# A change to a kernel

A Trainium2 kernel in Tile for eight cores. Each change is traced through the code before it is run; then its result is given, and at the end why.

## The inputs

From the reference program:

~~~python
kernel_name = 'mk_flamingo_gated_d1_seqx_r4_59e8da'
~~~

The reference program's inputs, by name, type and shape, before any split over the cores:

~~~text
x: bfloat16 [4, 512, 512]
fside_BxS2xS2_0: bfloat16 [4, 512, 512]
ctx_1024: bfloat16 [4, 512, 256]
g_xattn: bfloat16 [1]
g_ffn: bfloat16 [1]
L0_ffn_gate_w: bfloat16 [16, 512]
L0_ffn_w_gate: bfloat16 [16, 512, 352]
L0_ffn_w_up: bfloat16 [16, 512, 352]
L0_ffn_w_down: bfloat16 [16, 352, 512]
L0_ffn_ws_gate: bfloat16 [512, 704]
L0_ffn_ws_up: bfloat16 [512, 704]
L0_ffn_ws_down: bfloat16 [704, 512]
~~~

## The kernel

This version passes the check below. Parts that the changes do not touch are left out, as marked.

~~~python
import concourse.bass as bass
from concourse import mybir
from concourse.libnrt import ArmIdentity, get_dma_mask_from_physical
F32 = mybir.dt.float32
BF = mybir.dt.bfloat16
F16 = mybir.dt.float16
I32 = mybir.dt.int32
U32 = mybir.dt.uint32
ALU = mybir.AluOpType
AF = mybir.ActivationFunctionType
AX = mybir.AxisListType
E = mybir.EngineType
GROUPS = [list(range(8))]
CORES = ("core_a", "core_b", "hbm")
PAIRS = ("core_a", "core_b")
EPS = 1e-6
LN_EPS = 1e-5
MAGIC = 1536.0
BIG = 2048.0
ROWS = 2304
MCH = [(0, 128), (128, 128), (256, 96)]
SCH = [(0, 128), (128, 128), (256, 128), (384, 128), (512, 128), (640, 64)]
def input_shard_spec():
    return {
        "x": (PAIRS, "hbm", None),
        "fside_BxS2xS2_0": (PAIRS, None, None),
        "ctx_1024": (PAIRS, None, None),
        "L0_ffn_w_gate": (CORES, None, None),
        "L0_ffn_w_up": (CORES, None, None),
        "L0_ffn_w_down": (CORES, None, None),
    }
def kernel(tc, ins, outs):
    nc = tc.nc
    V, S, G, T = nc.vector, nc.scalar, nc.gpsimd, nc.tensor
# ... lines 35 to 37 left out
    def after(ins_, *events):
        for e in events:
            tc.add_manual_dep(
                ins_.ins, e.ins.name,
                mybir.DependencyInfo(mybir.DependencyClass.Sync, mybir.DependencyReason.DATA),
                reason="load order",
            )
        return ins_
# ... lines 46 to 53 left out
    ):
        def st(shape, dt=F32, name=None, pool=None, **k):
            return (pool or sp).tile(shape, dt, name=name, **k)
        def ps(shape, dt=F32):
            return pp.tile(shape, dt, name="ps", tag="ps")
        def fl(t):
            return t[:].rearrange("p a b -> p (a b)")
        pid = nc.partition_id()
        x_sb = st([128, 2, 512], BF, "x_sb", wp)
# ... lines 63 to 78 left out
        xg = nc.dram_tensor("xg", [2560, 528], BF)
        yp = nc.dram_tensor("yp", [ROWS, 512], BF)
        e255d = nc.dram_tensor("e255d", [16, 512], BF)
# ... lines 82 to 87 left out
        zero = st([128, 1056], BF, "zero", cp)
        V.memset(zero[:, 0:512], 0.0)
        lneps = st([128, 1], F32, "lneps", cp)
        V.memset(lneps[:], LN_EPS)
        warm = st([128, 1], F32, "warm", cp)
        def table(f):
            S.activation(warm[:], lneps[:], f)
# ... lines 95 to 104 left out
        V.tensor_scalar(out=id32[:], in0=iota_f[:], scalar1=col[:], scalar2=None, op0=ALU.is_equal)
        idb = st([128, 128], BF, "idb", cp)
# ... lines 107 to 109 left out
        hot = fp.tile([128, 512], F32, name="hot")
        def heat(n, cols=512):
            for _ in range(n):
                T.matmul(hot[:, 0:cols], zero[:, 0:128], zero[:, 0:cols], start=True, stop=True)
# ... lines 114 to 119 left out
        with cc_ctx as cc:
            sems = cc.sems
            def send(i, dst, src, **kind):
                return cc.remote_dma_broadcast_einops(dst, src, remote_sem=sems[i], **kind)
            def bcast(i, dst, src, **kind):
                inc = send(i, dst, src, **kind)
                return cc.wait_inc(sems[i], inc, acquire=[dst])
            def stats(src, j, mv):
                b6 = rp.tile([128, 6], F32, name="b6")
                V.bn_stats(out=b6[:], in_=src)
                V.bn_aggr(out=mv[:, j], in_=b6[:])
            def rowbc(colt, n, b=None, lo=0):
                b = b or ps([128, n, 128])
                for c in range(n):
                    T.transpose(b[:, lo + c], colt[:, lo + c:lo + c + 1].broadcast_to([128, 128]), id32[:])
                return b
# ... lines 136 to 157 left out
            def iota_part(i):
                G.tensor_scalar(out=iotaL[:, 32 * i:32 * i + 32], in0=iota_i[:, 32 * i:32 * i + 32].unsqueeze(2).broadcast_to([128, 32, 16]), scalar1=-BIG, scalar2=None, op0=ALU.add)
# ... lines 160 to 167 left out
            for j in range(2):
                stats(x_sb[:, j], j, mv)
                S.activation(sd[:, j:j + 1], mv[:, j, 1:2], AF.Sqrt, bias=lneps[:])
            pT = []
            for j in range(2):
                V.reciprocal(rs[:, j:j + 1], sd[:, j:j + 1])
                V.tensor_scalar(out=xn[:, j], in0=x_sb[:, j], scalar1=mv[:, j, 0:1], scalar2=rs[:, j:j + 1], op0=ALU.subtract, op1=ALU.mult)
                p = ps([128, 4, 128])
                for c in range(4):
                    T.transpose(p[:, c], xn[:, j, c * 128:(c + 1) * 128], id32[:])
                pT.append(p)
            heat(4)
            for c in range(2):
                S.activation(aw[:, 2 * c:2 * c + 2], w_sb[:, 2 * c:2 * c + 2], AF.Abs)
            ta = st([128, 2, 512], BF, "ta")
            V.tensor_tensor(out=ta[:, 0], in0=aw[:, 0], in1=aw[:, 1], op=ALU.max)
            V.tensor_reduce(out=amx[:, 0], in_=pT[0][:], axis=AX.X, op=ALU.max, apply_absolute_value=True)
            V.tensor_reduce(out=amx[:, 1], in_=pT[1][:], axis=AX.X, op=ALU.max, apply_absolute_value=True)
            got1 = bcast(0, amx_all[:], fl(amx), repeat="R p f -> S p R f")
            G.memset(zero[:, 512:1056], 0.0)
            iota_part(1)
            iota_part(2)
# ... lines 190 to 194 left out
            def colmax_t(t, n):
                p = ps([128, n, 128], BF)
                for c in range(n):
                    T.transpose(p[:, c], t[:, c * 128:(c + 1) * 128], idb[:])
                return p
            def colmax(p, n, name):
                m = st([128, n], F32, name + "m")
                V.tensor_reduce(out=m[:], in_=p[:], axis=AX.X, op=ALU.max, apply_absolute_value=True)
                m1 = st([128, n], F32, name + "m1")
                V.tensor_scalar(out=m1[:], in0=m[:], scalar1=EPS, scalar2=None, op0=ALU.max)
                r = st([128, n], F32, name + "r")
                V.reciprocal(r[:], m1[:])
                return r
            gwc = st([16, 512], F32, "gwc", cp)
            gsum = st([16, 1], F32, "gsum", cp)
# ... lines 210 to 212 left out
            gjunk = st([16, 512], BF, "gjunk", cp)
            S.activation(gjunk[:], gw_sb[:], AF.Copy, accum_out=gsum[:])
            pm1 = st([128, 4], F32, "pm1")
            V.tensor_reduce(out=pm1[:], in_=amx_all[:, bass.ds((pid // 2) * 2, 2)].rearrange("p r (j c) -> p c r j", c=4), axis=AX.XY, op=ALU.max)
            wr = colmax(cp_, 4, "cw")
            dwT = st([128, 2, 512], BF, "dwT")
            dp = ps([128, 2, 512], BF)
            for o in range(2):
                for c in range(4):
                    T.transpose(dp[:, o, c * 128:(c + 1) * 128], dw_sb[:, c, o * 128:(o + 1) * 128], idb[:])
            S.copy(dwT[:], dp[:])
            heat(6)
            cdm = st([128, 2], F32, "cdm")
            def cd_max(o):
                V.tensor_reduce(out=cdm[:, o:o + 1], in_=dwT[:, o], axis=AX.X, op=ALU.max, apply_absolute_value=True)
            wsg = st([128, 4, 704], BF, "wsg", wp)
            nc.sync.dma_start(out=wsg[:], in_=ins["L0_ffn_ws_gate"].rearrange("(c p) i -> p c i", p=128))
            wsu = st([128, 4, 704], BF, "wsu", wp)
            after(nc.sync.dma_start(out=wsu[:], in_=ins["L0_ffn_ws_up"].rearrange("(c p) i -> p c i", p=128)), got1)
            wg, wu, wd = [], [], []
            def load_expert(k, got=None):
                a = st([128, 4, 352], BF, f"wg{k}", wp)
                ld = nc.sync.dma_start(out=a[:], in_=ins["L0_ffn_w_gate"][k].rearrange("(c p) i -> p c i", p=128))
                if got is not None:
                    after(ld, got)
                b = st([128, 4, 352], BF, f"wu{k}", wp)
                nc.sync.dma_start(out=b[:], in_=ins["L0_ffn_w_up"][k].rearrange("(c p) i -> p c i", p=128))
                c = st([128, 3, 512], BF, f"wd{k}", wp)
                nc.sync.dma_start(out=c[:, 0:2], in_=ins["L0_ffn_w_down"][k, 0:256].rearrange("(c p) h -> p c h", p=128))
                nc.sync.dma_start(out=c[0:96, 2], in_=ins["L0_ffn_w_down"][k, 256:352])
                wg.append(a); wu.append(b); wd.append(c)
            load_expert(0)
            nc.sync.dma_start(out=xg[1024:1280].rearrange("(p j) d -> p (j d)", j=2), in_=zero[:])
            def smooth(mx, n, wr, name):
                pm = mx
                q = st([128, n], F32, name + "q")
                V.scalar_tensor_tensor(out=q[:], in0=pm[:], scalar=EPS, in1=wr[:], op0=ALU.max, op1=ALU.mult)
                s = st([128, n], F32, name + "s")
                S.activation(s[:], q[:], AF.Sqrt)
                s2 = st([128, n], F32, name + "s2")
                V.tensor_scalar(out=s2[:], in0=s[:], scalar1=EPS, scalar2=None, op0=ALU.max)
                r = st([128, n], F32, name + "r")
                V.reciprocal(r[:], s2[:])
                return s2, r
            s1, r1 = smooth(pm1, 4, wr, "sm1")
            cd_max(0)
            sb = rowbc(s1, 4)
            sb2 = rowbc(s1, 4)
            rb = rowbc(r1, 4)
            heat(6)
            sbS = st([128, 512], F32, "sbS")
            rbS = st([128, 512], F32, "rbS")
            def scales(rm, sc, inv):
                V.tensor_scalar(out=sc, in0=rm, scalar1=EPS, scalar2=1.0 / 127.0, op0=ALU.max, op1=ALU.mult)
                V.reciprocal(inv, sc)
            def rowmax(mag, row, acc, n):
                junk = rp.tile([128, n], BF, name=f"junk{n}")
                V.tensor_tensor_reduce(out=junk[:], in0=mag, in1=row, scale=1.0, scalar=0.0, op0=ALU.mult, op1=ALU.max, accum_out=acc)
            def quant(src, inv, nk, eng=None):
                q = rp.tile([128, nk * 128], F16, name=f"q{nk}{eng is V}")
                if eng is V:
                    V.tensor_scalar(out=q[:], in0=src, scalar1=inv, scalar2=MAGIC, op0=ALU.mult, op1=ALU.add)
                else:
                    S.activation(q[:], src, AF.Copy, scale=inv, bias=MAGIC)
                p = ps([128, nk, 128], F16)
                for k in range(nk):
                    T.transpose(p[:, k], q[:, k * 128:(k + 1) * 128], id16[:])
                return p
            def evac(eng, dst, p):
                if eng is S:
                    S.activation(dst, p[:], AF.Copy, bias=-MAGIC)
                else:
                    V.tensor_scalar(out=dst, in0=p[:], scalar1=-MAGIC, scalar2=None, op0=ALU.add)
            ws = st([128, 2, 512], F32, "ws")
            xs = st([128, 2, 512], F32, "xs")
# ... lines 288 to 299 left out
            def mine(t, i):
                return t[:, bass.ds(par + 2 * i, 1)].rearrange("p o d -> p (o d)")
            def w_max(i):
                rowmax(mine(aw, i), fl(sb), w1_(wm, i), 512)
            def x_max(j):
                rowmax(ax[:, j], fl(rb), w1_(xm, j), 512)
            def sc_(rm, sc):
                V.tensor_scalar(out=sc, in0=rm, scalar1=EPS, scalar2=1.0 / 127.0, op0=ALU.max, op1=ALU.mult)
            S.copy(sbS[:], fl(sb2))
# ... lines 309 to 322 left out
            p0 = quant(ws[:, 0], w1_(winv, 0), 4)
            heat(1)
            p1 = quant(ws[:, 1], w1_(winv, 1), 4)
            heat(2)
            evac(S, wqs(0), p0)
            V.reciprocal(xinv[:], xsc[:])
            evac(S, wqs(1), p1)
            for arm in tc.SwitchCoreId([E.Pool], n=128):
                me = arm.logical % 8
                to = ArmIdentity(phys[arm.logical - me + (me ^ 1)], n=128).pa
                mask = get_dma_mask_from_physical(arm.pa.phys, to.phys)
                back = get_dma_mask_from_physical(to.phys, arm.pa.phys)
                cc.remote_dma(wq[:, 1], wq[:, 0], remote_sem=sems[4], pid=to.pnc, routing_id=to.rid, dma_engine_mask=mask)
                gotp = cc.wait_inc(sems[4], bin(back).count("1"), acquire=[wq[:, 1]])
            xscb_p = rowbc(xsc, 2)
            xscb = st([128, 256], F32, "xscb")
            px1 = quant(xs[:, 1], w1_(xinv, 1), 4, V)
            heat(1)
            px0 = quant(xs[:, 0], w1_(xinv, 0), 4)
            heat(1)
            S.copy(xscb[:], fl(xscb_p))
            table(AF.Silu)
            tg = st([128, 2], F32, "tg", cp)
            S.activation(tg[:], gx_sb[:], AF.Tanh)
            evac(V, xq(1), px1)
            evac(V, xq(0), px0)
            cd_max(1)
            cdm1 = st([128, 2], F32, "cdm1")
            V.tensor_scalar(out=cdm1[:], in0=cdm[:], scalar1=EPS, scalar2=None, op0=ALU.max)
            dr = st([128, 2], F32, "dr")
            V.reciprocal(dr[:], cdm1[:])
            iota_part(3)
            G.tensor_scalar(out=gmean[:], in0=gsum[:], scalar1=1.0 / 512.0, scalar2=None, op0=ALU.mult)
            G.tensor_scalar(out=gwc[:], in0=gw_sb[:], scalar1=gmean[:], scalar2=None, op0=ALU.subtract)
            aT = st([128, 2, 256], F32, "aT")
            ama = st([128, 3], F32, "ama")
            hs = st([128, 2, 2, 256], F32, "hs")
            sg = st([128, 2, 256], F32, "sg")
            hp = {}
            for i in range(2):
                for o in range(2):
                    hp[o, i] = ps([128, 256])
                    for k in range(4):
                        T.matmul(hp[o, i][:], ints_of(o)[:, k, i * 128:(i + 1) * 128], xqT[:, k], start=(k == 0), stop=(k == 3))
            def hid(o, i):
                V.scalar_tensor_tensor(out=hs[:, o, i], in0=hp[o, i][:], scalar=w1_(scales_of(o), i), in1=xscb[:], op0=ALU.mult, op1=ALU.mult)
                if i == 0:
                    S.activation(sg[:, o], hs[:, o, 0], AF.Silu)
            def unit(o):
                V.tensor_tensor(out=aT[:, o], in0=sg[:, o], in1=hs[:, o, 1], op=ALU.mult)
            def unit_max(o):
                V.tensor_reduce(out=ama[:, o:o + 1], in_=aT[:, o], axis=AX.X, op=ALU.max, apply_absolute_value=True)
            hid(0, 0)
            hid(1, 0)
            hid(0, 1)
            unit(0)
            hid(1, 1)
            unit(1)
            unit_max(0)
            S.copy(ama[:, 2:3], ama[:, 0:1])
            unit_max(1)
            pg = ps([128, 4, 16])
            for c in range(4):
                T.transpose(pg[:, c], gwc[:, c * 128:(c + 1) * 128], id32[0:16, 0:16])
            got2 = bcast(1, ama_all[:], ama[:], repeat="R p f -> S p R f")
            xT = xs[:, 0].bitcast(BF).rearrange("p (j c q) -> p j c q", j=2, c=4)
            pxT = ps([128, 2, 4, 128], BF)
            for j in range(2):
                for c in range(4):
                    T.transpose(pxT[:, j, c], x_sb[:, j, c * 128:(c + 1) * 128], idb[:])
            table(AF.Sqrt)
            S.copy(gwT[:], pg[:])
            S.copy(xT, pxT[:])
            tmp3 = st([128, 4, 16], F32, "tmp3")
            def split3(eng, src, pieces, n):
                t = tmp3[:, 0:n]
                eng.tensor_copy(pieces[:, :, 0], src[:])
                eng.tensor_tensor(out=t, in0=src[:], in1=pieces[:, :, 0], op=ALU.subtract)
                eng.tensor_copy(pieces[:, :, 1], t)
                eng.tensor_tensor(out=pieces[:, :, 2], in0=t, in1=pieces[:, :, 1], op=ALU.subtract)
            def sum3(out_, p):
                V.tensor_reduce(out=out_[:], in_=p[:].rearrange("p a s e -> p a e s"), axis=AX.X, op=ALU.add)
            gw3 = st([128, 4, 3, 16], BF, "gw3")
            split3(G, gwT, gw3, 4)
            lgx_p = ps([128, 2, 3, 16])
            heat(11)
            fl2 = st([128, 2], F32, "fl2")
            V.scalar_tensor_tensor(out=fl2[:], in0=ama[:, 0:2], scalar=EPS, in1=dr[:], op0=ALU.max, op1=ALU.mult)
            V.tensor_scalar(out=fl2[:], in0=fl2[:], scalar1=EPS * EPS, scalar2=None, op0=ALU.max)
            load_expert(1, gotp)
            wsd = st([128, 6, 512], BF, "wsd", wp)
            after(nc.sync.dma_start(out=wsd[:, 0:5], in_=ins["L0_ffn_ws_down"][0:640].rearrange("(c p) h -> p c h", p=128)), got2)
            nc.sync.dma_start(out=wsd[0:64, 5], in_=ins["L0_ffn_ws_down"][640:704])
            yz = yp[:, :].rearrange("(q p j) d -> p q (j d)", p=128, j=2)
            def zero_rows(q0, q1):
                return nc.sync.dma_start(out=yz[:, q0:q1], in_=zero[:, 0:1024].unsqueeze(1).broadcast_to([128, q1 - q0, 1024]))
            zero_rows(0, 5)
            pair = (pid // 2) * 2 + (pid + 1) % 2
            q3 = st([128, 2], F32, "q3")
            V.tensor_tensor(out=q3[:], in0=ama_all[:, bass.ds(pair, 1), 1:3].rearrange("p o c -> p (o c)"), in1=dr[:], op=ALU.mult)
            V.tensor_tensor(out=q3[:], in0=q3[:], in1=fl2[:], op=ALU.max)
            s3 = st([128, 2], F32, "s3")
            S.activation(s3[:], q3[:], AF.Sqrt)
            r3 = st([128, 2], F32, "r3")
            V.reciprocal(r3[:], s3[:])
            asT = st([128, 2, 256], F32, "asT")
            dm = st([128, 4], F32, "dm")
            am = st([128, 2], F32, "am")
            dsc = st([128, 4], F32, "dsc")
            dinv = st([128, 4], F32, "dinv")
            asc = st([128, 2], F32, "asc")
            ainv = st([128, 2], F32, "ainv")
            dst = st([128, 4], F32, "dst")
            dqT = st([128, 2, 512], BF, "dqT")
            aqT = st([128, 2, 256], BF, "aqT")
            def ds_mul(eng, o, half):
                cs = slice(256 * half, 256 * half + 256)
                if eng is S:
                    S.activation(ws[:, o, cs], dwT[:, o, cs], AF.Copy, scale=s3[:, o:o + 1])
                else:
                    V.tensor_scalar(out=ws[:, o, cs], in0=dwT[:, o, cs], scalar1=s3[:, o:o + 1], scalar2=None, op0=ALU.mult)
            def rows(src, b):
                p = ps([128, 2, 256])
                for c in range(2):
                    for o in range(2):
                        T.transpose(p[:, c, o * 128:(o + 1) * 128], src[:, o, 256 * b + c * 128:256 * b + c * 128 + 128], id32[:])
                return p
            qd = st([128, 4, 256], F16, "qd")
            qb = ws[:, 0].bitcast(BF).rearrange("p (a b) -> p a b", a=4)
            def quant_pair(p, inv, dst_, engs, ev, at=None):
                q = [rp.tile([128, 256], F16, name=f"qd{engs[c] is V}")[:] if at is None else qd[:, at + c] for c in range(2)]
                t = ps([128, 2, 256], F16)
                for c in range(2):
                    src = p[c][:] if isinstance(p, list) else p[:, c]
                    if engs[c] is V:
                        V.tensor_scalar(out=q[c], in0=src, scalar1=w1_(inv, c), scalar2=MAGIC, op0=ALU.mult, op1=ALU.add)
                    else:
                        S.activation(q[c], src, AF.Copy, scale=w1_(inv, c), bias=MAGIC)
                    for k in range(2):
                        T.transpose(t[:, k, c * 128:(c + 1) * 128], q[c][:, k * 128:(k + 1) * 128], id16[:])
                    heat(1, 256)
                return t
            def ints(c):
                V.tensor_scalar(out=qb[:, c], in0=qd[:, c], scalar1=-MAGIC, scalar2=None, op0=ALU.add)
            def row_max(p, m):
                V.tensor_reduce(out=m, in_=p[:], axis=AX.X, op=ALU.max, apply_absolute_value=True)
            ds_mul(S, 0, 0)
            ds_mul(V, 1, 0)
# ... lines 471 to 475 left out
            pd1 = rows(ws, 1)
            pa_ = [ps([128, 256]) for j in range(2)]
            for j in range(2):
                for o in range(2):
                    T.transpose(pa_[j][:, o * 128:(o + 1) * 128], asT[:, o, j * 128:(j + 1) * 128], id32[:])
            heat(1)
            for j in range(2):
                for c in range(4):
                    T.matmul(lgx_p[:, j].rearrange("p s e -> p (s e)"), xT[:, j, c], gw3[:, c].rearrange("p s e -> p (s e)"), start=(c == 0), stop=(c == 3))
            lgx = st([128, 2, 16], F32, "lgx")
            row_max(pd0, dm[:, 0:2])
            row_max(pd1, dm[:, 2:4])
            sc_(dm[:, 0:2], dsc[:, 0:2])
            sc_(dm[:, 2:4], dsc[:, 2:4])
            V.reciprocal(dinv[:, 0:2], dsc[:, 0:2])
            V.reciprocal(dinv[:, 2:4], dsc[:, 2:4])
            G.tensor_scalar(out=dst[:], in0=dsc[:], scalar1=tg[:, 0:1], scalar2=None, op0=ALU.mult)
            for j in range(2):
                row_max(pa_[j], am[:, j:j + 1])
            dscb_p = rowbc(dst, 4)
            dscb = st([128, 512], F32, "dscb")
            te0 = quant_pair(pd0, dinv[:, 0:2], dqT[:, :, 0:256], (S, S), V, 0)
            te1 = quant_pair(pd1, dinv[:, 2:4], dqT[:, :, 256:512], (S, S), V, 2)
            sum3(lgx, lgx_p)
            sc_(am[:], asc[:])
            ints(0)
            V.reciprocal(ainv[:], asc[:])
            ints(1)
            ta_ = quant_pair(pa_, ainv, aqT[:], (S, V), V)
            S.copy(dscb[:], fl(dscb_p))
            evac(V, dqT[:, :, 0:256], te0)
            ints(2)
            ints(3)
            gs_ = st([128, 4, 16], F32, "gs_")
            gs3 = st([128, 4, 3, 16], BF, "gs3")
            gp = ps([128, 2, 3, 16])
            gq = st([128, 2, 16], F32, "gq")
            gq3 = st([128, 2, 3, 16], BF, "gq3")
            G.tensor_tensor(out=gs_[:], in0=gwT[:], in1=dst[:].unsqueeze(2).broadcast_to([128, 4, 16]), op=ALU.mult)
            split3(G, gs_, gs3, 4)
            for k in range(2):
                for c in range(4):
                    T.matmul(gp[:, k].rearrange("p s e -> p (s e)"), qb[:, c, k * 128:(k + 1) * 128], gs3[:, c].rearrange("p s e -> p (s e)"), start=(c == 0), stop=(c == 3))
            evac(V, dqT[:, :, 256:512], te1)
            evac(V, aqT[:], ta_)
            sum3(gq, gp)
            split3(V, gq, gq3, 2)
            x1 = st([128, 2, 512], F32, "x1")
            m8 = st([128, 2, 8], F32, "m8")
            i8 = st([128, 2, 8], U32, "i8")
            mv2 = st([128, 2, 2], F32, "mv2")
            sd2 = st([128, 2], F32, "sd2")
            rs2 = st([128, 2], F32, "rs2")
            nb = st([128, 2], F32, "nb")
            nrs = st([128, 2], F32, "nrs")
            xb = st([128, 2, 512], BF, "xb")
            t1 = st([128, 2, 512], F32, "t1")
            yp_ = []
            for j in range(2):
                y = ps([128, 512])
                for k in range(2):
                    T.matmul(y[:], aqT[:, k, j * 128:(j + 1) * 128], dqT[:, k], start=(k == 0), stop=(k == 1))
                yp_.append(y)
            hiT = st([128, 4, 256], BF, "hiT")
            o12 = st([128, 2, 2, 16], F32, "o12")
            own = st([128, 2, 16], F16, "own")
            lg = st([128, 2, 16], F32, "lg")
            b6 = st([128, 6], F32, "b6x")
            S.activation(t1[:, 1], yp_[1][:], AF.Copy, scale=asc[:, 1:2])
            G.tensor_tensor(out=t1[:, 1], in0=t1[:, 1], in1=dscb[:], op=ALU.mult)
            V.scalar_tensor_tensor(out=t1[:, 0], in0=yp_[0][:], scalar=asc[:, 0:1], in1=dscb[:], op0=ALU.mult, op1=ALU.mult)
            lg2 = ps([128, 2, 3, 16])
            for j in range(2):
                for k in range(2):
                    T.matmul(lg2[:, j].rearrange("p s e -> p (s e)"), aqT[:, k, j * 128:(j + 1) * 128], gq3[:, k].rearrange("p s e -> p (s e)"), start=(k == 0), stop=(k == 1))
            heat(6)
            sum3(lg, lg2)
            for j in range(2):
                V.scalar_tensor_tensor(out=lg[:, j], in0=lg[:, j], scalar=asc[:, j:j + 1], in1=lgx[:, j], op0=ALU.mult, op1=ALU.add)
            V.tensor_tensor(out=x1[:, 0], in0=t1[:, 0], in1=x_sb[:, 0], op=ALU.add)
            for j in range(2):
                V.max(out=m8[:, j], in_=lg[:, j])
            V.bn_stats(out=b6[:], in_=x1[:, 0])
            for j in range(2):
                V.max_index(out=i8[:, j], in_max=m8[:, j], in_values=lg[:, j])
            V.bn_aggr(out=mv2[:, 0], in_=b6[:])
            for e in range(2):
                V.tensor_tensor(out=o12[:, e], in0=iota_f[:, 0:16].unsqueeze(1).broadcast_to([128, 2, 16]), in1=i8[:, :, e:e + 1].broadcast_to([128, 2, 16]), op=ALU.is_equal)
            V.tensor_tensor(out=own[:], in0=o12[:, 0], in1=o12[:, 1], op=ALU.add)
            bcast(2, m_all[:], fl(own), repeat="R p f -> S p R f")
            heat(6)
            z = st([128, 2], F32, "z")
            e2 = st([128, 2, 2], F32, "e2")
            def gather_x(j):
                return send(3, xg[1280 * j:1280 * j + 1024, 0:512].rearrange("(r p) d -> r p d", r=8), xb[:, j], repeat="R p f -> S R p f", local_sem=sems[14])
            S.activation(sd2[:, 0:1], mv2[:, 0, 1:2], AF.Sqrt, bias=lneps[:])
            V.reciprocal(rs2[:, 0:1], sd2[:, 0:1])
            V.tensor_scalar(out=xb[:, 0], in0=x1[:, 0], scalar1=mv2[:, 0, 0:1], scalar2=rs2[:, 0:1], op0=ALU.subtract, op1=ALU.mult)
            inc = gather_x(0)
            V.tensor_tensor(out=x1[:, 1], in0=t1[:, 1], in1=x_sb[:, 1], op=ALU.add)
            V.bn_stats(out=b6[:], in_=x1[:, 1])
            Mk = st([128, 2, 16], F16, "Mk")
            Mkf = fl(Mk)
            cnt = st([32, 1], F16, "cnt")
            ge = st([128, 2, 16], F32, "ge")
            lo = st([128, 2, 16], F16, "lo")
            heat(5)
            R = st([128, 2, 16, 2], F16, "R")
            L = st([128, 2, 128, 16], F16, "L")
            idx = st([128, 2, 2], U32, "idx")
            row = st([128, 2, 2], U32, "row")
            spare = st([128, 2, 2], F32, "spare")
            xe = st([128, 2, 2, 528], BF, "xe")
            V.bn_aggr(out=mv2[:, 1], in_=b6[:])
            S.activation(sd2[:, 1:2], mv2[:, 1, 1:2], AF.Sqrt, bias=lneps[:])
            V.tensor_copy(Mk[:].rearrange("p k (r j) -> p k r j", j=2),
                          m_all[:].rearrange("p r (j e) -> p r j e", j=2)[:, :, :, bass.ds(pid * 2, 2)].rearrange("p r j k -> p k r j"))
            pcnt = ps([32, 1])
            T.matmul(pcnt[:], Mkf, ones[:, 0:1], start=True, stop=True)
            pos = ps([128, 2, 16])
            T.matmul(fl(pos), utri[:], Mkf, start=True, stop=False)
            T.matmul(fl(pos), nbig[:], Mkf, start=False, stop=False)
            table(AF.Exp)
            V.reciprocal(rs2[:, 1:2], sd2[:, 1:2])
            V.tensor_copy(cnt[:], pcnt[:])
            T.matmul(fl(pos), cnt[:].broadcast_to([32, 128]), ut32[:], start=False, stop=True)
            V.tensor_scalar(out=xb[:, 1], in0=x1[:, 1], scalar1=mv2[:, 1, 0:1], scalar2=rs2[:, 1:2], op0=ALU.subtract, op1=ALU.mult)
            inc += gather_x(1)
            heat(2)
            pxb = []
            for j in range(2):
                p = ps([128, 4, 128], BF)
                for c in range(4):
                    T.transpose(p[:, c], xb[:, j, c * 128:(c + 1) * 128], idb[:])
                pxb.append(p)
                heat(1)
            V.tensor_scalar(out=nrs[:], in0=rs2[:], scalar1=-1.0, scalar2=None, op0=ALU.mult)
            V.tensor_scalar(out=ge[:], in0=pos[:], scalar1=128.0 - BIG, scalar2=None, op0=ALU.is_ge)
            V.tensor_tensor(out=nb[:], in0=m8[:, :, 0], in1=nrs[:], op=ALU.mult)
            V.scalar_tensor_tensor(out=lo[:], in0=ge[:], scalar=-128.0, in1=pos[:], op0=ALU.mult, op1=ALU.add)
            G.tensor_tensor(out=R[:, :, :, 1], in0=vc[:].unsqueeze(1).broadcast_to([128, 2, 16]), in1=ge[:], op=ALU.mult)
            G.tensor_tensor(out=R[:, :, :, 0], in0=vc[:].unsqueeze(1).broadcast_to([128, 2, 16]), in1=R[:, :, :, 1], op=ALU.subtract)
            for j in range(2):
                ex = rp.tile([128, 16], F32, name="ex")
                S.activation(ex[:], lg[:, j], AF.Exp, bias=nb[:, j:j + 1], scale=rs2[:, j:j + 1], accum_out=z[:, j:j + 1])
                S.activation(e2[:, j], m8[:, j, 0:2], AF.Exp, bias=nb[:, j:j + 1], scale=rs2[:, j:j + 1])
            for j in range(2):
                S.copy(hiT[:, :, j * 128:(j + 1) * 128], pxb[j][:])
            table(AF.Silu)
            pi = [ps([128, 32, 2]) for k in range(2)]
            def slots(k, i):
                V.tensor_tensor(out=L[:, k, :, i:i + 8], in0=iotaL[:, :, i:i + 8], in1=lo[:, k, i:i + 8].unsqueeze(1).broadcast_to([128, 128, 8]), op=ALU.is_equal)
            last_gather = [None]
            def locate(k):
                for i in range(16):
                    T.matmul(pi[k][:], L[:, k, :, i], R[:, k, i].unsqueeze(1).broadcast_to([128, 32, 2]), start=(i == 0), stop=(i == 15))
            def index(k):
                V.tensor_scalar(out=idx[:, k], in0=pi[k][:, 0], scalar1=1024.0, scalar2=None, op0=ALU.add)
            def gather(k):
                for hh in range(2):
                    last_gather[0] = G.indirect_dma_start(out=xe[:, k, hh], out_offset=None, in_=xg[:, :],
                                         in_offset=bass.IndirectOffsetOnAxis(ap=idx[:, k, hh:hh + 1], axis=0))
            aS = st([128, 6, 256], BF, "aS")
            def up_mm(wt, xT, o, n):
                p = ps([128, 256])
                for k in range(4):
                    T.matmul(p[0:n], wt[:, k, o:o + n], xT[:, k], start=(k == 0), stop=(k == 3))
                return p
            def up_act(dst, pgt, put, n):
                gs = rp.tile([128, 256], F32, name="gs")
                S.activation(gs[0:n], pgt[0:n], AF.Silu)
                V.tensor_tensor(out=dst, in0=gs[0:n], in1=put[0:n], op=ALU.mult)
            def up_piece(wt_g, wt_u, xT, dst, o, n):
                up_act(dst, up_mm(wt_g, xT, o, n), up_mm(wt_u, xT, o, n), n)
            def shared(m):
                o, n = SCH[m]
                up_piece(wsg, wsu, hiT, aS[0:n, m], o, n)
            slots(0, 0)
            slots(0, 8)
            locate(0)
            rz = st([128, 2], F32, "rz")
            V.reciprocal(rz[:], z[:])
            ew = st([128, 2, 2], F32, "ew")
            w12 = st([128, 2, 2, 16], F32, "w12")
            wown = st([128, 2, 16], F16, "wown")
            V.tensor_tensor(out=ew[:], in0=e2[:], in1=rz[:].unsqueeze(2).broadcast_to([128, 2, 2]), op=ALU.mult)
            for e in range(2):
                V.tensor_tensor(out=w12[:, e], in0=o12[:, e], in1=ew[:, :, e:e + 1].broadcast_to([128, 2, 16]), op=ALU.mult)
            V.tensor_tensor(out=wown[:], in0=w12[:, 0], in1=w12[:, 1], op=ALU.add)
            slots(1, 0)
            sg0 = up_mm(wsg, hiT, 0, 128)
            index(0)
            slots(1, 8)
            su0 = up_mm(wsu, hiT, 0, 128)
            locate(1)
            inc += send(3, xg[:, 512:528].rearrange("(j q) d -> j q d", j=2)[:, 0:1024].rearrange("j (r p) d -> r p j d", r=8), wown[:].bitcast(BF), repeat="R p j f -> S R p j f")
            cc.wait_inc(sems[3], inc, acquire=[xg[:, :]])
            gather(0)
            index(1)
# ... lines 675 to 684 left out
            def turn(k, hh, eng):
                p = ps([128, 4, 128], BF)
                for c in range(4):
                    T.transpose(p[:, c], xe[:, k, hh, c * 128:(c + 1) * 128], idb[:])
                if eng is S:
                    S.copy(xeT[:, k, :, hh * 128:(hh + 1) * 128], p[:])
                else:
                    V.tensor_copy(xeT[:, k, :, hh * 128:(hh + 1) * 128], p[:])
            def slot_w(k):
                V.tensor_copy(wsl[:, k], xe[:, k, :, bass.ds(pid * 2 + 512 + k, 1)].bitcast(F16))
            def gate_up(k, m):
                o, n = MCH[m]
                up_piece(wg[k], wu[k], xeT[:, k], aE[0:n, k, m], o, n)
            def down_e(k, hh):
                p = ps([128, 512])
                for m, (o, n) in enumerate(MCH):
                    T.matmul(p[:], aE[0:n, k, m, hh * 128:(hh + 1) * 128], wd[k][0:n, m], start=(m == 0), stop=(m == 2))
                if hh:
                    S.activation(eo[:, k, 1], p[:], AF.Copy, scale=wsl[:, k, 1:2])
                else:
                    V.tensor_scalar(out=eo[:, k, 0], in0=p[:], scalar1=wsl[:, k, 0:1], scalar2=None, op0=ALU.mult)
                return p
            def scatter(k):
                prev = None
                for hh in (1, 0):
                    sc = G.indirect_dma_start(out=yp[:, :], out_offset=bass.IndirectOffsetOnAxis(ap=row[:, k, hh:hh + 1], axis=0),
                                              in_=eo[:, k, hh], in_offset=None, **({"compute_op": ALU.add} if k == 1 else {}))
                    if prev is not None:
                        tc.declare_no_dep(sc.ins, prev.ins, reason="rows of one expert are distinct")
                    prev = sc
            def half_mm(p, wt, o, n, hh):
                t = slice(hh * 128, hh * 128 + 128)
                for k in range(4):
                    T.matmul(p[0:n, t], wt[:, k, o:o + n], xeT[:, 0, k, t], start=(k == 0), stop=(k == 3))
# ... lines 719 to 774 left out
            def exchange(q):
                j, h = quarters[q]
                return send(6 + q, parts[q][:], yp[1280 * j:1280 * j + 1024, 256 * h:256 * h + 256], rearrange="R (S p) f -> S p R f", local_sem=sems[14])
            inc6 = [exchange(q) for q in range(3)] + [None]
            cc.wait_inc(sems[5], inc5, acquire=[e255d[:, :]])
            e255s = st([16, 512], BF, "e255s")
            nc.sync.dma_start(out=e255s[:], in_=e255d[:, :])
            fin = [ps([128, 256]) for q in range(4)]
            def down(q):
                j, h = quarters[q]
                cs = slice(256 * h, 256 * h + 256)
                for m, (o, n) in enumerate(SCH):
                    T.matmul(fin[q][:], aS[0:n, m, j * 128:(j + 1) * 128], wsd[0:n, m, cs], start=(m == 0), stop=False)
            def late(q):
                j, h = quarters[q]
                T.matmul(fin[q][:], wvT[:, j], e255s[:, 256 * h:256 * h + 256], start=False, stop=False)
            down(0)
            pv = ps([16, 2, 128], BF)
            for j in range(2):
                T.transpose(pv[:, j], wvb[:, j], idb[:])
# ... lines 795 to 799 left out
            def combine(q):
                j, h = quarters[q]
                cc.wait_inc(sems[6 + q], inc6[q], acquire=[parts[q][:]])
                for r in range(8):
                    T.matmul(fin[q][:], idb[:], parts[q][:, r], start=False, stop=(r == 7))
                V.scalar_tensor_tensor(out=fin_all[q][:, 0], in0=fin[q][:], scalar=tg[:, 1:2], in1=x1[:, j, 256 * h:256 * h + 256], op0=ALU.mult, op1=ALU.add)
            def deliver(qs, then=None):
                for arm in tc.SwitchCoreId([E.Pool, E.SP], n=128):
                    me = arm.logical % 8
                    base = arm.logical - me
                    dst0 = ArmIdentity(phys[base], n=128).pa
                    if then is not None and not me:
                        inc6[then] = exchange(then)
                    for q in qs:
                        j, h = quarters[q]
                        if me:
                            mask = get_dma_mask_from_physical(arm.pa.phys, dst0.phys)
                            cc.remote_dma(fin_all[q][:, me], fin_all[q][:, 0], remote_sem=sems[10 + q], pid=dst0.pnc, routing_id=dst0.rid, dma_engine_mask=mask)
                        else:
                            tot = sum(bin(get_dma_mask_from_physical(ArmIdentity(phys[base + i], n=128).pa.phys, arm.pa.phys)).count("1") for i in range(1, 8))
                            cc.wait_inc(sems[10 + q], tot, acquire=[fin_all[q][:]])
                            nc.sync.dma_start(out=out[:].rearrange("b (r j p) d -> j p (b r) d", r=2, j=2)[j, :, :, 256 * h:256 * h + 256], in_=fin_all[q][:])
                    if then is not None and me:
                        inc6[then] = exchange(then)
            combine(0)
            deliver([0], then=3)
            combine(1)
            down(3)
            late(3)
            combine(2)
            combine(3)
            deliver([1, 2, 3])
            cc.wait_inc(sems[14], 6 * G.remote_dma_broadcast_local_sem_inc, acquire_for_writing=[yp[:, :], xb[:]], block_collective=True)
~~~

## The check

Each version is built for the chip and then run in the instruction-level simulator with its race detector on. The run must end, and the outputs must be finite and agree with the reference within bounds. A version can fail by a data race, a semaphore race, a deadlock, NaN or inf, wrong values, a read of memory that it has not written, or a refusal by the build. The simulator fills memory that was never written with NaN and refuses most reads of bytes that still belong to an earlier tile. Tile gives a tile its slot at its first write; tiles of one tag take their slots in the order in which the code first writes them, while other ready work may be reordered; a deadlock over slots is found when the kernel is built.

## Change 1, to the kernel above

~~~diff
--- before.py
+++ after.py
@@ -226,9 +226,11 @@
             def cd_max(o):
                 V.tensor_reduce(out=cdm[:, o:o + 1], in_=dwT[:, o], axis=AX.X, op=ALU.max, apply_absolute_value=True)
             wsg = st([128, 4, 704], BF, "wsg", wp)
-            nc.sync.dma_start(out=wsg[:], in_=ins["L0_ffn_ws_gate"].rearrange("(c p) i -> p c i", p=128))
+            sg_in = ins["L0_ffn_ws_gate"].rearrange("(c p) i -> p c i", p=128)
+            nc.sync.dma_start(out=wsg[:, 0:2], in_=sg_in[:, 0:2])
+            after(nc.sync.dma_start(out=wsg[:, 2:4], in_=sg_in[:, 2:4]), got1)
             wsu = st([128, 4, 704], BF, "wsu", wp)
-            after(nc.sync.dma_start(out=wsu[:], in_=ins["L0_ffn_ws_up"].rearrange("(c p) i -> p c i", p=128)), got1)
+            nc.sync.dma_start(out=wsu[:], in_=ins["L0_ffn_ws_up"].rearrange("(c p) i -> p c i", p=128))
             wg, wu, wd = [], [], []
             def load_expert(k, got=None):
                 a = st([128, 4, 352], BF, f"wg{k}", wp)
@@ -242,7 +244,6 @@
                 nc.sync.dma_start(out=c[0:96, 2], in_=ins["L0_ffn_w_down"][k, 256:352])
                 wg.append(a); wu.append(b); wd.append(c)
             load_expert(0)
-            nc.sync.dma_start(out=xg[1024:1280].rearrange("(p j) d -> p (j d)", j=2), in_=zero[:])
             def smooth(mx, n, wr, name):
                 pm = mx
                 q = st([128, n], F32, name + "q")
@@ -379,7 +380,7 @@
             hid(1, 1)
             unit(1)
             unit_max(0)
-            S.copy(ama[:, 2:3], ama[:, 0:1])
+            G.tensor_copy(ama[:, 2:3], ama[:, 0:1])
             unit_max(1)
             pg = ps([128, 4, 16])
             for c in range(4):
@@ -413,6 +414,7 @@
             wsd = st([128, 6, 512], BF, "wsd", wp)
             after(nc.sync.dma_start(out=wsd[:, 0:5], in_=ins["L0_ffn_ws_down"][0:640].rearrange("(c p) h -> p c h", p=128)), got2)
             nc.sync.dma_start(out=wsd[0:64, 5], in_=ins["L0_ffn_ws_down"][640:704])
+            nc.sync.dma_start(out=xg[1024:1280].rearrange("(p j) d -> p (j d)", j=2), in_=zero[:])
             yz = yp[:, :].rearrange("(q p j) d -> p q (j d)", p=128, j=2)
             def zero_rows(q0, q1):
                 return nc.sync.dma_start(out=yz[:, q0:q1], in_=zero[:, 0:1024].unsqueeze(1).broadcast_to([128, q1 - q0, 1024]))
@@ -496,16 +498,16 @@
             dscb = st([128, 512], F32, "dscb")
             te0 = quant_pair(pd0, dinv[:, 0:2], dqT[:, :, 0:256], (S, S), V, 0)
             te1 = quant_pair(pd1, dinv[:, 2:4], dqT[:, :, 256:512], (S, S), V, 2)
+            sc_(am[:], asc[:])
             sum3(lgx, lgx_p)
-            sc_(am[:], asc[:])
+            V.reciprocal(ainv[:], asc[:])
             ints(0)
-            V.reciprocal(ainv[:], asc[:])
+            ta_ = quant_pair(pa_, ainv, aqT[:], (S, V), V)
             ints(1)
-            ta_ = quant_pair(pa_, ainv, aqT[:], (S, V), V)
-            S.copy(dscb[:], fl(dscb_p))
-            evac(V, dqT[:, :, 0:256], te0)
             ints(2)
             ints(3)
+            evac(S, dqT[:, :, 0:256], te0)
+            S.copy(dscb[:], fl(dscb_p))
             gs_ = st([128, 4, 16], F32, "gs_")
             gs3 = st([128, 4, 3, 16], BF, "gs3")
             gp = ps([128, 2, 3, 16])
@@ -549,31 +551,37 @@
                 for k in range(2):
                     T.matmul(lg2[:, j].rearrange("p s e -> p (s e)"), aqT[:, k, j * 128:(j + 1) * 128], gq3[:, k].rearrange("p s e -> p (s e)"), start=(k == 0), stop=(k == 1))
             heat(6)
+            V.tensor_tensor(out=x1[:, 0], in0=t1[:, 0], in1=x_sb[:, 0], op=ALU.add)
             sum3(lg, lg2)
-            for j in range(2):
-                V.scalar_tensor_tensor(out=lg[:, j], in0=lg[:, j], scalar=asc[:, j:j + 1], in1=lgx[:, j], op0=ALU.mult, op1=ALU.add)
-            V.tensor_tensor(out=x1[:, 0], in0=t1[:, 0], in1=x_sb[:, 0], op=ALU.add)
+            V.bn_stats(out=b6[:], in_=x1[:, 0])
+            V.scalar_tensor_tensor(out=lg[:, 0], in0=lg[:, 0], scalar=asc[:, 0:1], in1=lgx[:, 0], op0=ALU.mult, op1=ALU.add)
+            V.bn_aggr(out=mv2[:, 0], in_=b6[:])
+            V.scalar_tensor_tensor(out=lg[:, 1], in0=lg[:, 1], scalar=asc[:, 1:2], in1=lgx[:, 1], op0=ALU.mult, op1=ALU.add)
             for j in range(2):
                 V.max(out=m8[:, j], in_=lg[:, j])
-            V.bn_stats(out=b6[:], in_=x1[:, 0])
+            G.tensor_tensor(out=x1[:, 1], in0=t1[:, 1], in1=x_sb[:, 1], op=ALU.add)
+            heat(6)
+            z = st([128, 2], F32, "z")
+            e2 = st([128, 2, 2], F32, "e2")
+            def gather_x(j, lo=0, hi=512):
+                return send(3, xg[1280 * j:1280 * j + 1024, lo:hi].rearrange("(r p) d -> r p d", r=8), xb[:, j, lo:hi], repeat="R p f -> S R p f", local_sem=sems[14])
+            S.activation(sd2[:, 0:1], mv2[:, 0, 1:2], AF.Sqrt, bias=lneps[:])
+            V.reciprocal(rs2[:, 0:1], sd2[:, 0:1])
+            V.tensor_scalar(out=xb[:, 0], in0=x1[:, 0], scalar1=mv2[:, 0, 0:1], scalar2=rs2[:, 0:1], op0=ALU.subtract, op1=ALU.mult)
+            inc = gather_x(0, 0, 256)
             for j in range(2):
                 V.max_index(out=i8[:, j], in_max=m8[:, j], in_values=lg[:, j])
-            V.bn_aggr(out=mv2[:, 0], in_=b6[:])
             for e in range(2):
                 V.tensor_tensor(out=o12[:, e], in0=iota_f[:, 0:16].unsqueeze(1).broadcast_to([128, 2, 16]), in1=i8[:, :, e:e + 1].broadcast_to([128, 2, 16]), op=ALU.is_equal)
             V.tensor_tensor(out=own[:], in0=o12[:, 0], in1=o12[:, 1], op=ALU.add)
             bcast(2, m_all[:], fl(own), repeat="R p f -> S p R f")
-            heat(6)
-            z = st([128, 2], F32, "z")
-            e2 = st([128, 2, 2], F32, "e2")
-            def gather_x(j):
-                return send(3, xg[1280 * j:1280 * j + 1024, 0:512].rearrange("(r p) d -> r p d", r=8), xb[:, j], repeat="R p f -> S R p f", local_sem=sems[14])
-            S.activation(sd2[:, 0:1], mv2[:, 0, 1:2], AF.Sqrt, bias=lneps[:])
-            V.reciprocal(rs2[:, 0:1], sd2[:, 0:1])
-            V.tensor_scalar(out=xb[:, 0], in0=x1[:, 0], scalar1=mv2[:, 0, 0:1], scalar2=rs2[:, 0:1], op0=ALU.subtract, op1=ALU.mult)
-            inc = gather_x(0)
-            V.tensor_tensor(out=x1[:, 1], in0=t1[:, 1], in1=x_sb[:, 1], op=ALU.add)
-            V.bn_stats(out=b6[:], in_=x1[:, 1])
+            inc += gather_x(0, 256, 512)
+            sum1 = st([128, 2], F32, "sum1")
+            nmean = st([128, 1], F32, "nmean")
+            S.activation(t1[:, 1], x1[:, 1], AF.Copy, accum_out=sum1[:, 0:1])
+            S.activation(nmean[:], sum1[:, 0:1], AF.Copy, scale=-1.0 / 512.0)
+            S.activation(t1[:, 1], x1[:, 1], AF.Square, bias=nmean[:], accum_out=sum1[:, 1:2])
+            S.activation(sd2[:, 1:2], sum1[:, 1:2], AF.Sqrt, bias=lneps[:], scale=1.0 / 512.0)
             Mk = st([128, 2, 16], F16, "Mk")
             Mkf = fl(Mk)
             cnt = st([32, 1], F16, "cnt")
@@ -586,8 +594,19 @@
             row = st([128, 2, 2], U32, "row")
             spare = st([128, 2, 2], F32, "spare")
             xe = st([128, 2, 2, 528], BF, "xe")
-            V.bn_aggr(out=mv2[:, 1], in_=b6[:])
-            S.activation(sd2[:, 1:2], mv2[:, 1, 1:2], AF.Sqrt, bias=lneps[:])
+            table(AF.Exp)
+            V.reciprocal(rs2[:, 1:2], sd2[:, 1:2])
+            V.tensor_scalar(out=xb[:, 1], in0=x1[:, 1], scalar1=nmean[:], scalar2=rs2[:, 1:2], op0=ALU.add, op1=ALU.mult)
+            inc += gather_x(1)
+            heat(2)
+            pxb = []
+            for j in range(2):
+                p = ps([128, 4, 128], BF)
+                for c in range(4):
+                    T.transpose(p[:, c], xb[:, j, c * 128:(c + 1) * 128], idb[:])
+                pxb.append(p)
+                heat(1)
+            V.tensor_scalar(out=nrs[:], in0=rs2[:], scalar1=-1.0, scalar2=None, op0=ALU.mult)
             V.tensor_copy(Mk[:].rearrange("p k (r j) -> p k r j", j=2),
                           m_all[:].rearrange("p r (j e) -> p r j e", j=2)[:, :, :, bass.ds(pid * 2, 2)].rearrange("p r j k -> p k r j"))
             pcnt = ps([32, 1])
@@ -595,23 +614,10 @@
             pos = ps([128, 2, 16])
             T.matmul(fl(pos), utri[:], Mkf, start=True, stop=False)
             T.matmul(fl(pos), nbig[:], Mkf, start=False, stop=False)
-            table(AF.Exp)
-            V.reciprocal(rs2[:, 1:2], sd2[:, 1:2])
+            V.tensor_tensor(out=nb[:], in0=m8[:, :, 0], in1=nrs[:], op=ALU.mult)
             V.tensor_copy(cnt[:], pcnt[:])
             T.matmul(fl(pos), cnt[:].broadcast_to([32, 128]), ut32[:], start=False, stop=True)
-            V.tensor_scalar(out=xb[:, 1], in0=x1[:, 1], scalar1=mv2[:, 1, 0:1], scalar2=rs2[:, 1:2], op0=ALU.subtract, op1=ALU.mult)
-            inc += gather_x(1)
-            heat(2)
-            pxb = []
-            for j in range(2):
-                p = ps([128, 4, 128], BF)
-                for c in range(4):
-                    T.transpose(p[:, c], xb[:, j, c * 128:(c + 1) * 128], idb[:])
-                pxb.append(p)
-                heat(1)
-            V.tensor_scalar(out=nrs[:], in0=rs2[:], scalar1=-1.0, scalar2=None, op0=ALU.mult)
             V.tensor_scalar(out=ge[:], in0=pos[:], scalar1=128.0 - BIG, scalar2=None, op0=ALU.is_ge)
-            V.tensor_tensor(out=nb[:], in0=m8[:, :, 0], in1=nrs[:], op=ALU.mult)
             V.scalar_tensor_tensor(out=lo[:], in0=ge[:], scalar=-128.0, in1=pos[:], op0=ALU.mult, op1=ALU.add)
             G.tensor_tensor(out=R[:, :, :, 1], in0=vc[:].unsqueeze(1).broadcast_to([128, 2, 16]), in1=ge[:], op=ALU.mult)
             G.tensor_tensor(out=R[:, :, :, 0], in0=vc[:].unsqueeze(1).broadcast_to([128, 2, 16]), in1=R[:, :, :, 1], op=ALU.subtract)
@@ -829,4 +835,4 @@
             combine(2)
             combine(3)
             deliver([1, 2, 3])
-            cc.wait_inc(sems[14], 6 * G.remote_dma_broadcast_local_sem_inc, acquire_for_writing=[yp[:, :], xb[:]], block_collective=True)
+            cc.wait_inc(sems[14], 7 * G.remote_dma_broadcast_local_sem_inc, acquire_for_writing=[yp[:, :], xb[:]], block_collective=True)
~~~

### Trace

1. Hunks in order.
   - Load: `wsg` becomes two DMAs, and the `got1` dependency moves from `wsu` to `wsg[:, 2:4]`.
   - The zero DMA to `xg[1024:1280]` moves from behind `load_expert(0)` to behind the `wsd` loads.
   - `ama[:, 2:3]` is copied by GpSimd, not ScalarE.
   - Down quantization: `sc_(am)`, `ainv` and `ta_` move up. `te0` is evacuated by ScalarE, and `dscb` is copied after it.
   - Norm: block 0's statistics move up, in among the `lg` work. `x1[:, 1]` moves to GpSimd. `gather_x` takes a column range, and block 0 goes out in two halves around `bcast(2)`. Block 1's statistics move to ScalarE with new tiles `sum1`, `nmean`.
   - Order: `xb[:, 1]`, its send and the `pxb` transposes come before `Mk`, `pcnt`, `pos` on tag "ps".
   - Final wait: `sems[14]` goes from 6 to 7 increments.

2. Weight loads. `sg_in` is `p c i` with c = 4. The slices `0:2` and `2:4` match `wsg[:, 0:2]` and `wsg[:, 2:4]`, and the union is the whole tile. Does dropping `got1` from `wsu` expose anything? `wsu` is an input load into a fresh tile, read only by `up_mm` matmuls that depend on it. `got1` is already defined at `got1 = bcast(0, ...)`. It is a Pool wait on other cores' sends, and each core issues its own send 0 without needing `wsg`, so no cycle forms.

3. The late zero DMA. `zero[:]` is complete: columns 0:512 by `V.memset`, 512:1056 by `G.memset(zero[:, 512:1056], 0.0)`, both earlier in the code. Could it collide with remote writes? `gather_x(0, ...)` writes rows 0..1023 and `gather_x(1)` rows 1280..2303. The weight send takes q in 0..1023 of each 1280-row half, the same rows. Rows 1024..1279 are touched only locally. The reader is `indirect_dma_start(... in_=xg[:, :])`, which comes later in the code, so the read-after-write on `xg` gets a semaphore. `cc.wait_inc(sems[3], inc, acquire=[xg[:, :]])` also spans those rows. The order does not lean on queue position.

4. `G.tensor_copy(ama[:, 2:3], ama[:, 0:1])`: both operands are SBUF fp32, legal for GpSimd. The source is written by `unit_max(0)` just above, and `unit_max(1)` writes the disjoint column 1. `bcast(1, ama_all[:], ama[:], ...)` is now a Pool-issued DMA reading Pool-written bytes. The Trainium skill warns that consecutive Pool instructions are no barrier between the Q7 cores, so a completion wait is needed. Both accesses name the tile `ama`, so the dependency is tracked and the wait generated; this is no critical section.

5. Down quantization, new VectorE order: `sc_(am)`, `sum3(lgx)`, `ainv`, `ints(0)`, `ta_`'s VectorE half, `ints(1..3)`. `am` is written by the `row_max(pa_[j], ...)` loop above. `asc` precedes `ainv`, and `ainv` precedes `ta_`. ScalarE does te0's two, te1's two, ta_'s one, `evac(S, ..., te0)`, then `S.copy(dscb)`.
   Is the new evacuation legal and equal? It is `S.activation(dst, p[:], AF.Copy, bias=-MAGIC)` from fp16 PSUM to bf16 SBUF. ScalarE may read PSUM at any dtype. The value 1536 + n minus 1536 is n with |n| ≤ 127, exact in bf16. The `dqT` halves 0:256 and 256:512 come from ScalarE and VectorE, and the `y` matmuls read both with dependencies.

6. PSUM slots there. The number of buffers is in the omitted lines. The first-write order is still `dscb_p`, te0, te1, `ta_`, `gp`, since `ta_` stays ahead of `gp`. `ta_`'s transposes need only `pa_`, `ainv` and `id16`. The later release of `dscb_p` and te0 waits only on ScalarE work that needs the earlier quantizations, te0's transposes and `rowbc(dst, 4)`. No instruction in that list waits on a tile behind it.

7. Block 0. `V.bn_stats(b6, x1[:, 0])` and `V.bn_aggr(mv2[:, 0])` both precede `sd2[:, 0:1]`. `b6` is now used once. The two unrolled `lg` updates match the loop: scalars `asc[:, 0:1]`, `asc[:, 1:2]`, addends `lgx[:, 0]`, `lgx[:, 1]`. `m8` precedes `max_index`, which precedes `o12`, `own` and `bcast(2)`.

8. Split send. `gather_x(0, 0, 256)`: destination [8, 128, 256], source [128, 256]. `gather_x(0, 256, 512)` fills the remaining columns. `gather_x(1)` defaults to 0:512. `inc` is assigned, then added to three times: second half, block 1, weights. All are `sems[3]`, waited once at the total, so no intermediate value decides anything.
   Does the wait on `sems[2]` between the halves deadlock? Every core issues send 2 before its own wait, and `own` depends on nothing remote after stage 1. The wait ends everywhere, then the second half goes.

9. Local count. Sends with `local_sem=sems[14]`: three `gather_x` and four `exchange` (0, 1, 2 directly, 3 inside `deliver`, once per arm). Three plus four is 7, the new constant. The weight send has no `local_sem`. The printed senders agree; lines 719 to 774 are partly hidden.

10. Block 1 statistics. `G.tensor_tensor(out=x1[:, 1], in0=t1[:, 1], in1=x_sb[:, 1])` has only SBUF inputs, and `t1[:, 1]` comes from ScalarE then GpSimd. ScalarE then overwrites `t1[:, 1]` as scratch, a write-after-read on a tracked tile; no later printed line reads `t1[:, 1]`.
    `sum1[:, 0]` = Σx and `nmean` = −Σx/512. `Square` with `bias=nmean` gives (x − mean)², and `sum1[:, 1]` = Σ(x − mean)². `Sqrt` with `scale=1/512` and `bias=lneps` gives sqrt(var + eps). The activation form func(scale·in + bias) supports this. `xb[:, 1]` = (x1 + nmean)·rs2, as before the change.
    Could the second accumulation include the first? `z` is used the same way: two columns, no clear in the printed lines, and each must be its own row's sum. The accumulators are fp32. The two pointer scalars share fp32.

11. Stale names: `mv2[:, 1]` is no longer written. The printed readers use `mv2[:, 0, ...]` only. `rs2[:, 1:2]` is written before `xb[:, 1]`, and `nrs` reads both columns afterwards. `nb` follows `m8` and `nrs`; the Exp activations follow `nb`. `gather_x`'s parameter `lo` is local and does not hide the tile `lo` elsewhere.

12. Reordered "ps" tiles: first writes are now pxb0, pxb1, pcnt, pos, pi0, sg0, su0, pi1. `pxb` is held until `S.copy(hiT...)`, behind Exp, which needs `nb`, `lg` and `rs2` but neither `pos` nor `pi`. So `pxb` frees without any later "ps" tile. `pcnt` frees at `V.tensor_copy(cnt, pcnt)` and `pos` after `ge` and `lo`. On TensorE the `pxb` transposes wait on `xb[:, 1]`, which needs only GpSimd's add, ScalarE and VectorE. If seven slots exist, pi0 falls on a `yp_` slot, read long before. No cycle appears.
    `pos`'s three-part group keeps its start flag on the first matmul, and two live tiles never share a bank, so `first_mm` elsewhere does not clear its bits.

13. Space: `sum1` and `nmean` add a few bytes per partition; the total cannot be formed.

14. Weighing: no write, read, wait or count was found out of place. The riskiest new access is the send of `ama` after GpSimd's copy, closed by both instructions naming the tile `ama`. Next is the seventh local increment, closed by `7 * G.remote_dma_broadcast_local_sem_inc`. What is left is hidden lines and slot counts. The forecast is a pass.

Verdict before the run: it passes the check (chance of passing: 86 in 100).

### Result

The version passed the check.

## Why change 1 passed

A near version failed with a semaphore race:

~~~text
concourse.bass_interp.WorkerRaceCondition: Worker process crashed during simulation: 1 (exit code 1)
[cut]
~~~

From that version to this one:

~~~diff
--- before.py
+++ after.py
@@ -836,3 +836,3 @@
             combine(3)
             deliver([1, 2, 3])
-            cc.wait_inc(sems[14], 6 * G.remote_dma_broadcast_local_sem_inc, acquire_for_writing=[yp[:, :], xb[:]], block_collective=True)
+            cc.wait_inc(sems[14], 7 * G.remote_dma_broadcast_local_sem_inc, acquire_for_writing=[yp[:, :], xb[:]], block_collective=True)
~~~

The easiest place to break is the final count on `sems[14]`. The change splits block 0's send into `gather_x(0, 0, 256)` and `gather_x(0, 256, 512)`. With `gather_x(1)` that makes three sends carrying `local_sem=sems[14]`. `exchange` carries it too, for q = 0, 1, 2 in the list and q = 3 in one place of each `deliver` arm: four. Three plus four is 7; the version before had two plus four, 6.

The last line waits for `7 * G.remote_dma_broadcast_local_sem_inc`. With `block_collective=True` this runs as a Pool wait. A wait for all seven increments can end only after each increment has landed.

The near version differs only in that factor: 6 for the same seven sends. Any six could then meet the wait, and the seventh could land before or after it. The run died with `WorkerRaceCondition`. The cut message names no pair, but this factor is the only line that differs, so the fault is the short count on `sems[14]`: its last wait against the seventh, unannounced increment.

The rule, a settled fact about the tools rather than a skill page, is that the detector reports a send's increment that the wait did not count and that is ordered neither after the wait nor after the increments that the wait counted. The number of sends comes from the code. The effect of the short count on a chip is not run, and the simulator pass settles nothing there.

The trace in hindsight. The forecast was right. Step 9 decided it: three `gather_x` and four `exchange` give 7, and the recount agrees. Step 14 named the `ama` send as riskiest and the seventh increment second; the near run shows the second was the live one.

Step 2 is false in "It is a Pool wait on other cores' sends", said of `got1`: by default `cc.wait_inc` executes nothing and holds no engine. Step 8 is false in "The wait ends everywhere, then the second half goes": later uses of `m_all` wait for that count, and the second half does not use `m_all`, so it is not held by it.

Step 9 left lines 719 to 774 open; the passing 7 and the failing 6 speak against another sender there. Step 12's seven slots were a guess; the pass rules out only a slot deadlock.

To carry over. When a change splits a send that carries a `local_sem`, recount every send on that semaphore, including those inside switch arms, and compare the total with the factor in the final `cc.wait_inc`.
